# A change to a kernel

A Trainium2 kernel in raw Bass. Each change is traced through the code before it is run; then its result is given, and at the end why.

## The inputs

The reference program's inputs, by name, type and shape:

~~~text
L0_attn_hidden_states: float32 [1, 1024, 512]
L0_attn_Wq_a: float32 [512, 192]
L0_attn_q_a_ln_w: float32 [192]
L0_attn_Wq_b: float32 [192, 6144]
L0_attn_Wkv_a: float32 [512, 128]
L0_attn_kv_a_ln_w: float32 [64]
L0_attn_Wkv_b: float32 [64, 8192]
L0_attn_Wo: float32 [4096, 512]
L0_ffn_gate_w: float32 [1792, 512]
L0_ffn_gate_su: float32 [1792, 4]
L0_ffn_gate_sv: float32 [4, 512]
L0_ffn_up_w: float32 [1792, 512]
L0_ffn_up_su: float32 [1792, 4]
L0_ffn_up_sv: float32 [4, 512]
L0_ffn_down_w: float32 [512, 1792]
L0_ffn_down_su: float32 [512, 4]
L0_ffn_down_sv: float32 [4, 1792]
L1_attn_attn_qkvw: float32 [512, 1536]
L1_attn_attn_qkvb: float32 [1536]
L1_attn_attn_ow: float32 [512, 512]
L1_attn_attn_ob: float32 [512]
L1_ffn_qweight: int32 [512, 512]
L1_ffn_scales: float32 [8192, 1]
L1_ffn_zeros: float32 [8192, 1]
L1_ffn_bias: float32 [512]
~~~

## The kernel

This version passes the check below. Parts that the changes do not touch are left out, as marked.

~~~python
import concourse.bass as bass
from concourse import mybir
from contextlib import ExitStack
F32 = mybir.dt.float32
F32R = mybir.dt.float32r
BF16 = mybir.dt.bfloat16
I32 = mybir.dt.int32
ALU = mybir.AluOpType
ACT = mybir.ActivationFunctionType
AX = mybir.AxisListType
P = 128
S = 1024
D = 512
NT = S // P
ND = D // P
BANK = 512
NHALF = S // BANK
LN_EPS = 1e-5
H = 32
QR, CR = 192, 64
NOPE, ROPE, VD = 128, 64, 128
# ... lines 22 to 30 left out
HD = 16
GROUPS = H // 4
MHA_SCALE = float(HD ** -0.5)
QGROUP = 32
def wait(engine, semaphore, value):
    if isinstance(value, int) and value <= 0:
        return
    engine.wait_ge(semaphore, value)
# ... lines 39 to 47 left out
def norm_block(nc, name, x, hT, ident, project=None, out_dram=None, x_dram=None, scalar_work=None, vector_work=None,
               sync_work=None, projected=None, hT_dram=None):
    with ExitStack() as ctx:
        sem = lambda n: ctx.enter_context(nc.semaphore(f"{name}_{n}"))
        sb = lambda n, s, d=F32: ctx.enter_context(nc.sbuf_tensor(f"{name}_{n}", s, d))
# ... lines 53 to 55 left out
        if hT is not None:
            h_ready, ht_ready, ht_used = sem("h_ready"), sem("ht_ready"), sem("ht_used")
            parts = isinstance(hT, tuple)
# ... lines 59 to 64 left out
        py = [ctx.enter_context(nc.psum_tensor(f"{name}_py{i}", [P, D], F32)) for i in range(2)]
# ... lines 66 to 72 left out
        ahead = int(hT is not None and scalar_work is None)
# ... lines 74 to 96 left out
        def _(act):
# ... lines 98 to 101 left out
            for t in range(NT):
# ... lines 103 to 109 left out
                if hT is not None:
                    act.wait_ge(ht_ready, t + 1)
                    nc.scalar.copy((hT[0] if parts else hT)[:, :, t * P:(t + 1) * P], pt[t % 2][:]
                                   ).then_inc(hT_hi_ready if parts else ht_used, 1)
        @block.vector
        def _(dve):
            done = [0]
            def then(instruction):
                done[0] += 1
                instruction.then_inc(dve_done, 1)
                dve.wait_ge(dve_done, done[0])
# ... lines 121 to 130 left out
            def take_x(t):
                if x_dram is not None:
                    dve.wait_ge(x_in[sum(t >= end for _, end in x_tiles)], 16)
                if project is not None:
                    n = norms * t
                    reciprocal(n)
                    nc.vector.tensor_scalar(yn[:], py[t % 2][:], mv[:, n % 2, 0:1], rstd[:, n % 2:n % 2 + 1],
                                            ALU.subtract, ALU.mult).then_inc(y_used, 1)
# ... lines 139 to 147 left out
            def put_h(t):
                if hT is not None:
# ... lines 150 to 152 left out
                    nc.vector.tensor_scalar(hn[:, t % 2, :], x[:, t, :], mv[:, n % 2, 0:1], rstd[:, n % 2:n % 2 + 1],
                                            ALU.subtract, ALU.mult).then_inc(h_ready, 1)
# ... lines 155 to 201 left out
def front(nc, io, ident, m, pe_scratch, rows_scratch):
    sem = Semaphores(nc, "fr")
    with ExitStack() as ctx:
        sb = lambda n, s, d=F32: ctx.enter_context(nc.sbuf_tensor(f"fr_{n}", s, d))
# ... lines 206 to 213 left out
        raw, qn = sb("raw", [P, NT, QR + CR + ROPE]), sb("qn", [P, NT, QR])
# ... lines 215 to 229 left out
        ps = [ctx.enter_context(nc.psum_tensor(f"fr_ps{i}", [P, BANK], F32)) for i in range(8)]
        pt = [ps[i][:].rearrange("p (k n) -> p k n", k=ND) for i in range(2)]
        down, turn = ps[2:4], ps[4:6]
        pq, turned = ps[0:4], [ps[i][:].rearrange("p (k n) -> p k n", k=4) for i in range(6, 8)]
# ... lines 234 to 247 left out
        half = QR - P
        @block.sync
        def _(sp):
            rows = io["x"].rearrange("(t p) d -> p t d", p=P)
            sp.dma_start(x[:, 0:1, :], rows[:, 0:1, :]).then_inc(x_in[0], 16)
            sp.dma_start(ident[:], io["ident"]).then_inc(ident_in, 16)
            sp.dma_start(x[:, 1:2, :], rows[:, 1:2, :]).then_inc(x_in[1], 16)
            sp.dma_start(w_a[:], io["w_a"]).then_inc(w_a_in, 16)
            for t in range(2, NT, 2):
                sp.dma_start(x[:, t:t + 2, :], rows[:, t:t + 2, :]).then_inc(x_in[1 + t // 2], 16)
# ... lines 258 to 338 left out
        def _(act):
# ... lines 340 to 345 left out
            def take_down(t):
# ... lines 347 to 352 left out
                nc.scalar.copy(raw[:, t, :], down[t % 2][:, 0:QR + CR + ROPE]).then_inc(down_used, 1)
# ... lines 354 to 376 left out
            def take_pe(n):
# ... lines 378 to 381 left out
                nc.scalar.copy(pe_out[:, c % 2, :, tile_of(t)], turned[n % 2]).then_inc(pt_used, 1)
# ... lines 383 to 405 left out
        def _(dve):
            done = [0]
            def then(instruction):
                done[0] += 1
                instruction.then_inc(dve_done, 1)
                dve.wait_ge(dve_done, done[0])
# ... lines 412 to 416 left out
            def put_h(t):
# ... lines 418 to 420 left out
                nc.vector.tensor_scalar(hn[:, t % HN, :], x[:, t, :], mv[:, t, 0:1], ln_rstd[:, t:t + 1],
                                        ALU.subtract, ALU.mult).then_inc(h_ready, 1)
# ... lines 423 to 484 left out
        def _(pool):
            nc.gpsimd.memset(w_pe_lo[half:P, 1, :].bitcast(F32), 0.0).then_inc(pool_done, 1)
            pool.wait_ge(pool_done, 1)
            for n in range(WCUT):
                a, cut = n // (WCUT // 2), H * ROPE // (WCUT // 2)
                rows = slice(0, P if a == 0 else half)
                cols = slice(n % (WCUT // 2) * cut, (n % (WCUT // 2) + 1) * cut)
                pool.wait_ge(w_hi_ready, n + 1)
                nc.gpsimd.tensor_tensor(w_pe_lo[rows, a, cols], w_pe[rows, a, cols], w_pe_hi[rows, a, cols].bitcast(F32),
                                        ALU.subtract).then_inc(w_ready, 1)
# ... lines 495 to 504 left out
def mla_heads(nc, io, ident, m, pe_scratch, r_scratch, a_scratch):
    sem = Semaphores(nc, "mh")
    with ExitStack() as ctx:
        sb = lambda n, s, d=F32: ctx.enter_context(nc.sbuf_tensor(f"mh_{n}", s, d))
# ... lines 509 to 519 left out
        probs = sb("probs", [P, 2, S])
        minus_max = sb("minus_max", [P, 4])
# ... lines 522 to 526 left out
        score_ps = [ctx.enter_context(nc.psum_tensor(f"mh_score{i}", [P, S], F32)) for i in range(2)]
        turn_ps = [ctx.enter_context(nc.psum_tensor(f"mh_turn{i}", [P, 4, P], F32)) for i in range(2)]
        mix_ps = ctx.enter_context(nc.psum_tensor("mh_mix", [P, BANK], F32))
# ... lines 530 to 535 left out
        scores_ready, max_ready, probs_ready = sem("scores_ready"), sem("max_ready"), sem("probs_ready")
# ... lines 537 to 557 left out
        def _(sp):
# ... lines 559 to 565 left out
            def spread_rows(i, half):
# ... lines 567 to 571 left out
                for e in range(2):
                    row = r_scratch[i, half, 4 * e:4 * e + 4, :].rearrange("t q -> (t q)").unsqueeze(0)
                    sp.dma_start(spread[e * CR:(e + 1) * CR, :], row.to_broadcast([CR, BANK])).then_inc(spread_in, 16)
            def store(i, half):
                sp.wait_ge(mix_taken, 2 * i + half + 1)
                tiles = a_scratch[4 * half:4 * half + 4, :, i, :].rearrange("t p q -> p t q")
                sp.dma_start(tiles, mixed[:].rearrange("p (t q) -> p t q", t=4)).then_inc(mixed_out, 16)
# ... lines 579 to 599 left out
        def _(pe):
# ... lines 601 to 622 left out
            def prep_rows(i, half):
                pe.wait_ge(prep_used, row_no(i, half))
                pe.wait_ge(inverse_ready, 2 * i + half + 1)
                nc.tensor.transpose(prep_ps[0:8, 0:P], inverse[:, half, :], ident[:]).then_inc(prep_ready, 1)
            def scores(i, s):
                t, e = divmod(s, 2)
                if s == 0 or s == 8:
                    pe.wait_ge(prep_used, queries_no(i, s // 8) + 1)
                    pe.wait_ge(pe_lo_ready, 4 * i + 2 + s // 4)
                wait(pe, probs_ready, SLOTS * i + s - 1)
                q = slice(t * P, (t + 1) * P)
                for k0, k1, base in score_pieces(t):
                    out, k = score_ps[s % 2][:, base + k0:base + k1], slice(k0, k1)
                    diagonal = k1 == (t + 1) * P
                    nc.tensor.matmul(out, q_hi[:, i % 2, e, q], m["kt_hi"][e][:, k], start=True, stop=False)
                    nc.tensor.matmul(out, q_hi[:, i % 2, e, q], m["kt_lo"][e][:, k], start=False, stop=False)
                    last = nc.tensor.matmul(out, q_lo[:, i % 2, e, q], m["kt_hi"][e][:, k], start=False, stop=not diagonal)
                    if diagonal:
                        last = nc.tensor.matmul(score_ps[s % 2][:, base + k1 - P:base + k1], ident_bf[:], mask[:],
                                                start=False, stop=True)
                last.then_inc(scores_ready, 1)
            def turn(i, s):
                t, e = divmod(s, 2)
                pe.wait_ge(probs_ready, SLOTS * i + s + 1)
                if s >= 8 or e == 0:
                    wait(pe, dve_turned, dve_groups_before(i, s))
                    for j in range(min(t + 1, 4)):
                        last = nc.tensor.transpose(turn_ps[0][:, j, :], probs[:, s % 2, j * P:(j + 1) * P], ident[:])
                    last.then_inc(turns_ready, 1)
                if s >= 8 or e == 1:
                    wait(pe, act_turned, act_groups_before(i, s))
                    for j in range(4 if s >= 8 else 0, t + 1):
                        last = nc.tensor.transpose(turn_ps[1][:, j % 4, :], probs[:, s % 2, j * P:(j + 1) * P], ident[:])
                    last.then_inc(turns_ready, 1)
# ... lines 657 to 715 left out
        def _(act):
# ... lines 717 to 719 left out
            def take_output(i):
                act.wait_ge(prep_ready, output_no(i) + 1)
                nc.scalar.mul(w_hi[:, i, :], prep_ps[:], m["kw2"][:, 0:1]).then_inc(w_out_ready, 1)
            def take_queries(i, half):
                act.wait_ge(prep_ready, queries_no(i, half) + 1)
                for e in range(2):
                    rows = rows_of(e)[0]
                    last = nc.scalar.copy(q_hi[rows, i % 2, e, half_of(half)], prep_ps[rows, :])
                last.then_inc(q_hi_ready, 1)
            def take_rotary(i, e):
                act.wait_ge(pe_in, 16 * (i + 1))
                rows = rows_of(e)[1]
                nc.scalar.copy(q_hi[rows, i % 2, e, :], pe32[rows, :]).then_inc(pe_hi_ready, 1)
# ... lines 733 to 736 left out
            def exp(i, s):
                t, e = divmod(s, 2)
                n = SLOTS * i + s
                act.wait_ge(max_ready, n + 1)
                if n >= 2:
                    act.wait_ge(turns_ready, groups_before(i, s - 1) if s else groups_before(i, 0) - 2)
                base, width = score_pieces(t)[0][2], (t + 1) * P
                nc.scalar.activation(probs[:, s % 2, 0:width], score_ps[s % 2][:, base:base + width], ACT.Exp,
                                     bias=minus_max[:, s % 4:s % 4 + 1],
                                     accum_out=sums[:, i % 2, t // 4, 4 * e + t % 4:4 * e + t % 4 + 1]).then_inc(probs_ready, 1)
            def take_turned(i, s):
                t, e = divmod(s, 2)
                q = slice(t % 4 * P, (t % 4 + 1) * P)
                if s >= 8:
                    act.wait_ge(turns_ready, groups_before(i, s) + 2)
                    wait(act, mix_ready, 2 * i)
                    nc.scalar.copy(high_turned[:, 4:t + 1, e, q], turn_ps[1][:, 0:t - 3, :]).then_inc(act_turned, 1)
                elif e == 1:
                    act.wait_ge(turns_ready, groups_before(i, s) + 1)
                    wait(act, mix_ready, 2 * i - 1)
                    nc.scalar.copy(low_turned[:, 0:t + 1, e, q], turn_ps[1][:, 0:t + 1, :]).then_inc(act_turned, 1)
# ... lines 758 to 788 left out
        def _(dve):
            nc.vector.tensor_copy(mask[:], m["mask"][:]).then_inc(consts, 1)
            nc.vector.tensor_copy(ident_bf[:], ident[:]).then_inc(consts, 1)
# ... lines 792 to 797 left out
            def lower_output(i):
                dve.wait_ge(w_out_ready, i + 1)
                nc.vector.scalar_tensor_tensor(w_lo[:, i, :], prep_ps[:], m["kw2"][:, 0:1], w_hi[:, i, :].bitcast(F32),
                                               ALU.mult, ALU.subtract).then_inc(prep_used, 1)
            def lower_queries(i, half):
                dve.wait_ge(q_hi_ready, 2 * i + half + 1)
                for e in range(2):
                    rows = rows_of(e)[0]
                    place = (rows, i % 2, e, half_of(half))
                    last = nc.vector.tensor_tensor(q_lo[place], prep_ps[rows, :], q_hi[place].bitcast(F32), ALU.subtract)
                last.then_inc(prep_used, 1)
            def take_max(i, s):
                t = s // 2
                dve.wait_ge(scores_ready, SLOTS * i + s + 1)
                base, width = score_pieces(t)[0][2], (t + 1) * P
                nc.vector.reduce_max(minus_max[:, s % 4:s % 4 + 1], score_ps[s % 2][:, base:base + width], AX.X, negate=True
                                     ).then_inc(max_ready, 1)
            def take_turned(i, s):
                t, e = divmod(s, 2)
                q = slice(t % 4 * P, (t % 4 + 1) * P)
                if s >= 8:
                    dve.wait_ge(turns_ready, groups_before(i, s) + 1)
                    wait(dve, mix_ready, 2 * i)
                    nc.vector.tensor_copy(high_turned[:, 0:4, e, q], turn_ps[0][:]).then_inc(dve_turned, 1)
                elif e == 0:
                    dve.wait_ge(turns_ready, groups_before(i, s) + 1)
                    wait(dve, mix_ready, 2 * i - 1)
                    nc.vector.tensor_copy(low_turned[:, 0:t + 1, e, q], turn_ps[0][:, 0:t + 1, :]).then_inc(dve_turned, 1)
            def invert(i, half):
                dve.wait_ge(probs_ready, SLOTS * i + 8 * (half + 1))
# ... lines 828 to 830 left out
            def take_mix(i, half):
# ... lines 832 to 835 left out
                nc.vector.tensor_tensor(mixed[:], mix_ps[:], spread[:], ALU.mult).then_inc(mix_taken, 1)
# ... lines 837 to 872 left out
        def _(pool):
            nc.gpsimd.memset(absorbed_lo[QR - P:P, 1, :].bitcast(F32), 0.0).then_inc(zeroed, 1)
            for i in range(PAIRS):
                pool.wait_ge(pe_hi_ready, 2 * (i + 1))
                for half in range(2):
                    for e in range(2):
                        rows = rows_of(e)[1]
                        place = (rows, i % 2, e, half_of(half))
# ... lines 881 to 890 left out
def mla_output(nc, io, ident, m, a_scratch, x_dram_out, hT_dram, out_dram):
    with ExitStack() as ctx:
        sem = lambda n: ctx.enter_context(nc.semaphore(f"mo_{n}"))
        sb = lambda n, s, d=F32: ctx.enter_context(nc.sbuf_tensor(f"mo_{n}", s, d))
# ... lines 895 to 898 left out
        flat = lambda part, t: part[:, t % 2, :, :].rearrange("p a n -> p (a n)")
# ... lines 900 to 902 left out
        def scalar_work(act, t):
            act.wait_ge(a_loaded[t % 2], 16 * (t // 2 + 1))
            wait(act, used, t - 1)
            nc.scalar.copy(flat(a_hi, t), a_in[:, t % 2, :]).then_inc(a_hi_ready, 1)
# ... lines 907 to 922 left out
def ffn_inner(nc, io, hT_dram, x, d, down_hi, down_lo):
    with ExitStack() as ctx:
        sem = lambda s: ctx.enter_context(nc.semaphore(f"ff_{s}"))
        sb = lambda n, s, dt=F32: ctx.enter_context(nc.sbuf_tensor(f"ff_{n}", s, dt))
# ... lines 927 to 941 left out
        cleared, sides_in, hT_in = sem("cleared"), sem("sides_in"), [sem(f"hT_in{i}") for i in range(NHALF)]
# ... lines 943 to 948 left out
        last = NI // 2 - 1
# ... lines 950 to 958 left out
        def _(pool):
            nc.gpsimd.memset(sides_f[:, RIGHT:SIDES], 0.0).then_inc(cleared, 1)
# ... lines 961 to 963 left out
        def _(sp):
# ... lines 965 to 967 left out
            sp.wait_ge(cleared, 2)
# ... lines 969 to 979 left out
        def _(pe):
            def scales(it, a):
# ... lines 982 to 1002 left out
            pe.wait_ge(hT_ready, NHALF)
# ... lines 1004 to 1042 left out
        def _(dve):
            def scale(it, a):
                dve.wait_ge(w_in[a], 16 * times(it, a))
                wait(dve, scale_ready, it + 1)
                nc.vector.tensor_tensor(w[:, a, :], w[:, a, :], scale_ps[:], ALU.mult).then_inc(scaled, 1)
# ... lines 1048 to 1054 left out
            def join(it, half):
                wait(dve, gated_ready, 2 * it + half + 1)
                wait(dve, up_ready, 2 * it + half + 1)
                nc.vector.tensor_tensor(d[:, bass.ds(it, 1), half_of(half)].rearrange("p a n -> p (a n)"),
                                        gated[:, half, :], up_ps[half][:], ALU.mult).then_inc(d_ready, 1)
            nc.vector.memset(sides_f[:, 0:RIGHT], 0.0).then_inc(cleared, 1)
# ... lines 1061 to 1064 left out
            for half in range(NHALF):
                dve.wait_ge(hT_hi_ready, half + 1)
                nc.vector.tensor_tensor(hT_lo[:, :, half_of(half)], hT[:, :, half_of(half)],
                                        hT_hi[:, :, half_of(half)].bitcast(F32), ALU.subtract).then_inc(hT_ready, 1)
            scale(0, 0)
            lower(0, 0)
            def body(it, a):
                if not is_last(it):
                    scale(it + 1, 1 - a)
                join(it, 0)
                if not is_last(it):
                    lower(it + 1, 1 - a)
                join(it, 1)
            looped(dve, body)
def mha_inputs(nc, io, h, spare, w_hi, w_lo, hi, lo, scratch):
    with ExitStack() as ctx:
        sem = lambda s: ctx.enter_context(nc.semaphore(f"ai_{s}"))
        sb = lambda n, s, dt=F32: ctx.enter_context(nc.sbuf_tensor(f"ai_{n}", s, dt))
# ... lines 1083 to 1086 left out
        ps = [ctx.enter_context(nc.psum_tensor(f"ai_ps{i}", [P, BANK], F32)) for i in range(4)]
# ... lines 1088 to 1092 left out
        NQK = 2 * ND * NHALF
        of = lambda part, c: part[:, ND * c:ND * (c + 1), :]
        @block.sync
        def _(sp):
# ... lines 1097 to 1101 left out
            for n in range(NQK):
                blk, half = divmod(n, NHALF)
                for part, buf, done in ((0, hi, hi_ready), (1, lo, lo_ready)):
                    sp.wait_ge(done, n + 1)
# ... lines 1106 to 1117 left out
        def _(pe):
            for n in range(NQK + NT):
                wait(pe, full_ready, min(n - 3, NQK))
                wait(pe, v_ready, n - 3 - NQK)
                blk, half = divmod(n, NHALF)
# ... lines 1123 to 1134 left out
        def _(act):
# ... lines 1136 to 1140 left out
            for n in range(NQK):
                blk = n // NHALF
# ... lines 1143 to 1146 left out
                nc.scalar.activation(full[:, n % 3, :], ps[n % 4][:], ACT.Identity, bias=bias_qk[:, blk:blk + 1]
                                     ).then_inc(full_ready, 1)
        @block.vector
        def _(dve):
            def lower(c):
                dve.wait_ge(w_hi_ready, c + 1)
                nc.vector.tensor_tensor(of(w_lo, c), w[c], of(w_hi, c).bitcast(F32), ALU.subtract).then_inc(w_ready, 1)
            for v in values:
                nc.vector.memset(v[:, :, HD:2 * HD], 1.0)
            lower(0)
            for n in range(NQK):
                if n in (1, 3):
                    lower((n + 1) // 2)
                dve.wait_ge(full_ready, n + 1)
                if n >= 3:
                    dve.wait_ge(part_out[n % 3], 32 * (n // 3))
                nc.vector.tensor_copy(hi[:, n % 3, :], full[:, n % 3, :]).then_inc(hi_ready, 1)
                dve.wait_ge(hi_ready, n + 1)
                nc.vector.tensor_tensor(lo[:, n % 3, :], full[:, n % 3, :], hi[:, n % 3, :].bitcast(F32), ALU.subtract
                                        ).then_inc(lo_ready, 1)
            dve.wait_ge(bias_in, 32)
            for t in range(NT):
                dve.wait_ge(ready, NQK + t + 1)
                if t >= 2:
                    dve.wait_ge(v_out[t % 2], 16 * (t // 2))
                nc.vector.tensor_tensor(values[t % 2][:, :, 0:HD], ps[(NQK + t) % 4][:].rearrange("p (h r) -> p h r", h=H),
                                        bias_v[:].rearrange("p (h r) -> p h r", h=H), ALU.add).then_inc(v_ready, 1)
def mha_heads(nc, io, ident, scratch, later):
# ... lines 1175 to 1276 stand in the diff
        def _(pool):
            n = [0]
            def then(instruction):
# ... lines 1280 to 1324 stand in the diff
                half, j = divmod(u, NT)
                if u == 0:
                    wait(pe, v_in[a], 16 * (g // DEPTH + 1))
                if j == 0:
# ... lines 1329 to 1379 stand in the diff
                    exp(g, u, 1)
                    if u == 0 and g:
# ... lines 1382 to 1408 stand in the diff
        sb = lambda n, s, dt=F32: ctx.enter_context(nc.sbuf_tensor(f"ar_{n}", s, dt))
        sums, inverse = sb("sums", [H, S]), sb("inverse", [H, S])
        rows_hi, rows_lo = sb("rows_hi", [H, S], F32R), sb("rows_lo", [H, S], F32R)
        select_f, select = sb("select_f", [H, ND, P]), sb("select", [H, ND, P], F32R)
        c = sb("c", [P, ND, S])
        ps = [ctx.enter_context(nc.psum_tensor(f"ar_ps{i}", [P, BANK], F32)) for i in range(4)]
        loads, c_in = sem("loads"), sem("c_in")
        ready, spreads, c_ready, c_hi_ready = (sem(s) for s in ("ready", "spreads", "c_ready", "c_hi_ready"))
        block = ctx.enter_context(nc.Block())
        pieces = [(k, slice(half * BANK, (half + 1) * BANK)) for k in range(ND) for half in range(NHALF)]
        @block.sync
        def _(sp):
            sp.dma_start(sums[:], scratch["ctx"][:, HD, :]).then_inc(loads, 16)
            sp.dma_start(select_f[:], io["select_mha"]).then_inc(loads, 16)
            heads = P // HD
            for k in range(ND):
                for h in range(heads):
                    sp.dma_start(c[h * HD:(h + 1) * HD, k, :], scratch["ctx"][heads * k + h, 0:HD, :]).then_inc(c_in, 16)
        @block.tensor
        def _(pe):
            pe.wait_ge(ready, 4)
            for n, (k, cols) in enumerate(pieces):
                wait(pe, c_ready, n - 3)
                nc.tensor.matmul(ps[n % 4][:], select[:, k, :], rows_hi[:, cols], start=True, stop=False)
                nc.tensor.matmul(ps[n % 4][:], select[:, k, :], rows_lo[:, cols], start=False, stop=True).then_inc(spreads, 1)
        @block.scalar
        def _(act):
# ... lines 1436 to 1443 left out
        def _(dve):
# ... lines 1445 to 1447 left out
            nc.vector.tensor_tensor(rows_lo[:], inverse[:], rows_hi[:].bitcast(F32), ALU.subtract).then_inc(ready, 1)
            dve.wait_ge(c_in, 16 * H)
            def lower(n):
                k, cols = pieces[n]
                dve.wait_ge(c_hi_ready, n + 1)
                nc.vector.tensor_tensor(c_lo[:, k, cols], c[:, k, cols], c_hi[:, k, cols].bitcast(F32), ALU.subtract)
            for n, (k, cols) in enumerate(pieces):
                dve.wait_ge(spreads, n + 1)
                nc.vector.tensor_tensor(c[:, k, cols], c[:, k, cols], ps[n % 4][:], ALU.mult).then_inc(c_ready, 1)
# ... lines 1457 to 1459 left out
def two_layers(nc, io, out_dram, upto=4):
    with ExitStack() as ctx:
        sb = lambda n, s, dt=F32: ctx.enter_context(nc.sbuf_tensor(n, s, dt))
        ident = sb("ident", [P, P])
        x_dram_out = nc.dram_tensor("x_scratch", (S, D), F32, kind="Internal").ap()
        hT_dram = nc.dram_tensor("hT_scratch", (P, ND, S), F32, kind="Internal").ap()
        scratch = {"qk": nc.dram_tensor("qk_scratch", (2, 2 * D, S), F32, kind="Internal").ap(),
                   "rows_01": nc.dram_tensor("rows_01_scratch", (2, 4 * S), F32, kind="Internal").ap(),
                   "ctx": nc.dram_tensor("ctx_scratch", (H, HD + 1, S), F32, kind="Internal").ap(),
                   "v": nc.dram_tensor("v_scratch", (S, H * 2 * HD), F32, kind="Internal").ap()}
        scratch["pe"] = nc.dram_tensor("pe_scratch", (PAIRS, P, S), F32, kind="Internal").ap()
        scratch["inverse"] = nc.dram_tensor("inverse_scratch", (PAIRS, 2, 8, P), F32, kind="Internal").ap()
        scratch["a"] = nc.dram_tensor("a_scratch", (NT, P, PAIRS, P), F32, kind="Internal").ap()
        with ExitStack() as layer:
            sb = lambda n, s, dt=F32: layer.enter_context(nc.sbuf_tensor(n, s, dt))
            m = {"q1_hi": sb("q1_hi", [P, S], F32R), "q1_lo": sb("q1_lo", [P, S], F32R), "q2": sb("q2", [P, S], F32R),
                 "kt_hi": [sb(f"kt_hi{e}", [P, S], F32R) for e in range(2)],
                 "kt_lo": [sb(f"kt_lo{e}", [P, S], F32R) for e in range(2)],
                 "ck": sb("ck", [P, NT, 3 * CR]), "qw1": sb("qw1", [P, 1]), "qw2": sb("qw2", [QR - P, 1]),
                 "kw": sb("kw", [P, 2]), "kw2": sb("kw2", [P, 1]), "mask": sb("mask", [P, P])}
            front(nc, io, ident, m, scratch["pe"], scratch["rows_01"])
# ... lines 1481 to 1483 left out
            mla_heads(nc, io, ident, m, scratch["pe"], scratch["inverse"], scratch["a"])
            mla_output(nc, io, ident, m, scratch["a"], x_dram_out, hT_dram, out_dram if upto == 1 else None)
            if upto == 1:
                return
        x = ctx.enter_context(nc.sbuf_tensor("x", [P, NT, D], F32))
        with ExitStack() as layer:
            sb = lambda n, s, dt=F32: layer.enter_context(nc.sbuf_tensor(n, s, dt))
            d = sb("d", [P, NI, S])
            down_hi, down_lo = sb("down_hi", [P, NI, D], F32R), sb("down_lo", [P, NI, D], F32R)
            ffn_inner(nc, io, hT_dram, x, d, down_hi, down_lo)
            h = (sb("h_hi", [P, ND, S], F32R), sb("h_lo", [P, ND, S], F32R))
# ... lines 1495 to 1499 left out
            def vector_work(dve, t):
                dve.wait_ge(d_hi_ready, t + 1)
                nc.vector.tensor_tensor(d_lo[:, t % 2, :, :], d[:, :, t * P:(t + 1) * P],
                                        d_hi[:, t % 2, :, :].bitcast(F32), ALU.subtract).then_inc(d_lo_ready, 1)
# ... lines 1504 to 1510 left out
            if upto == 2:
                norm_block(nc, "n2", x, None, ident, out_dram=out_dram, **works)
                return
            norm_block(nc, "n2", x, h, ident, **works)
            ring = lambda part: part[:].rearrange("p a k n -> p (a k n)")[:, 0:3 * BANK].rearrange("p (a n) -> p a n", n=BANK)
            mha_inputs(nc, io, h, d, down_hi, down_lo, ring(d_hi), ring(d_lo), scratch)
        with ExitStack() as layer:
            sb = lambda n, s, dt=F32: layer.enter_context(nc.sbuf_tensor(n, s, dt))
            parts = lambda n, shape: [sb(f"{n}_{part}", shape, F32R) for part in ("hi", "lo")]
            later = {"w_out": parts("w_out", [P, ND, D]), "w_lin": parts("w_lin", [P, ND, D]),
# ... lines 1521 to 1540 left out
def layouts(i):
# ... lines 1542 to 1563 left out
    rows = np.arange(P)
# ... lines 1565 to 1587 left out
def kernel(**inputs):
# ... lines 1589 to 1593 left out
    io = {k[3:]: nc.dram_tensor(k, v.shape, mybir.dt.from_np(v.dtype), kind="ExternalInput").ap() for k, v in arrays.items()}
# ... lines 1595 to 1598 left out
~~~

## The check

Each version is built for the chip and then run in the instruction-level simulator with its race detector on. The run must end, and the outputs must be finite and agree with the reference within bounds. A version can fail by a data race, a semaphore race, a deadlock, NaN or inf, wrong values, a read of memory that it has not written, or a refusal by the build. The simulator fills memory that was never written with NaN and refuses most reads of bytes that still belong to an earlier tile. The race detector takes semaphore waits and drains, with what follows from them, as order. Queue order serves between TensorE's matmuls and transposes, except in the row-tile case below; on another engine it does not order a compute instruction's write after an earlier compute instruction's read, whatever the distance. It also counts as data races, when nothing orders them, two engines on one PSUM bank and 32-partition quadrant, reads included; two matmuls from different row tiles of one tiling mode into one bank and quadrant; and two Pool instructions in which different Q7 cores both read or both write the same 16 partitions, the cores being counted from each operand's start partition. A wait on an engine's compute instruction covers its earlier compute instructions. Most reads of SBUF or PSUM bytes last written under another tensor's name are refused, padding included.

## Change 1, to the kernel above

~~~diff
--- before.py
+++ after.py
@@ -1175,102 +1175,96 @@
     with ExitStack() as ctx:
         sem = lambda s: ctx.enter_context(nc.semaphore(f"ah_{s}"))
         sb = lambda n, s, dt=F32: ctx.enter_context(nc.sbuf_tensor(f"ah_{n}", s, dt))
-        MAX_ROW = 3 * HD
+        PARTS = 3 * HD
         DEPTH = 3
-        q_stack = [sb(f"q_stack{i}", [P, 4, S], F32R) for i in range(DEPTH)]
+        NUNIT = NHALF * NT
+        UNITS = GROUPS * NUNIT
+        HALF_MAX = 4 * NT
+        NMAX = NHALF * HALF_MAX
+        TOTAL = NMAX * GROUPS
+        PER_UNIT = NMAX // NUNIT
+        LEAD = 4 * PER_UNIT
+        FIRST = HALF_MAX + 4
+        STACK_DMAS = 12
+        q_stack = [sb(f"q_stack{i}", [P, 2, S], F32R) for i in range(DEPTH)]
         k_stack = [sb(f"k_stack{i}", [P, 2, S], F32R) for i in range(DEPTH)]
         v = [sb(f"v{i}", [P, NT, 4 * 2 * HD]) for i in range(DEPTH)]
         out = sb("out", [P, 2, S])
         raw, codes = sb("raw", [P, ND, D]), sb("codes", [P, ND, D], I32)
         zeros, scales = sb("zeros", [P, ND, D]), sb("scales", [P, ND, D])
         bias_f, ones_f = sb("bias_f", [1, 2, D]), sb("ones_f", [1, P])
-        half_max, row_max = sb("half_max", [P, 2, 4, NT, 2]), sb("row_max", [P, 4 * NT])
-        minus_max = sb("minus_max", [4 * NT, P], F32R)
+        minus_half = sb("minus_half", [P, TOTAL])
+        minus_max = [sb(f"minus_max{i}", [P, 32]) for i in range(NHALF)]
+        rows = [sb(f"rows{i}", [32, P]) for i in range(NHALF)]
         probs = sb("probs", [P, 4, 2 * BANK])
-        ring = [ctx.enter_context(nc.psum_tensor(f"ah_ring{i}", [P, BANK], F32)) for i in range(3)]
+        ring = ctx.enter_context(nc.psum_tensor("ah_ring", [P, 3, BANK], F32))
         score_ps = [ctx.enter_context(nc.psum_tensor(f"ah_score{i}", [P, 2, BANK], F32)) for i in range(2)]
         mix_ps = ctx.enter_context(nc.psum_tensor("ah_mix", [P, BANK], F32))
-        q_clear, k_clear = sem("q_clear"), sem("k_clear")
         ctx_out = [sem(f"ctx_out{i}") for i in range(2)]
         later_in, pool_done = sem("later_in"), sem("pool_done")
         stacks_in = [sem(f"stacks_in{i}") for i in range(DEPTH)]
         v_in = [sem(f"v_in{i}") for i in range(DEPTH)]
-        max_ready, max_taken, row_max_ready, turned, minus_ready, max_row_in = (sem(s) for s in (
-            "max_ready", "max_taken", "row_max_ready", "turned", "minus_ready", "max_row_in"))
+        rows_in = [sem(f"rows_in{i}") for i in range(NHALF)]
+        max_ready, max_taken, cleared, max_joined, rows_ready = (sem(s) for s in (
+            "max_ready", "max_taken", "cleared", "max_joined", "rows_ready"))
         scores_ready, probs_ready, mixed, out_taken = (sem(s) for s in ("scores_ready", "probs_ready", "mixed", "out_taken"))
         block = ctx.enter_context(nc.Block())
-        NUNIT = NHALF * NT
-        NMAX = 4 * NT * 2
-        AHEAD = 3
-        LATE = 4
-        PER_UNIT = NMAX // NUNIT
-        STACK_DMAS = 14
         qk_rows = scratch["qk"].rearrange("part (kind g p c d) s -> part kind g p d c s", kind=2, g=GROUPS, p=2, c=2)
         v_rows = scratch["v"].rearrange("(t p) n -> p t n", p=P)
         rows_01 = scratch["rows_01"].rearrange("n (h s) -> n h s", h=4)
-        def ring_place(g, n):
-            return NMAX * g + n + (g if n >= LATE else max(g - 1, 0))
-        def turn_place(g):
-            return NMAX * (g + 1) + g + (LATE if g + 1 < GROUPS else 0)
-        def free_place(pe, place):
-            if place < 0:
-                return
-            for g in range(GROUPS):
-                if turn_place(g) == place:
-                    pe.wait_ge(minus_ready, g + 1)
-                    return
-            turns = sum(turn_place(g) < place for g in range(GROUPS))
-            pe.wait_ge(max_taken, place - turns + 1)
+        stack_rows = lambda p, count: slice(64 * p, 64 * p + count)
+        def reduction_of(m):
+            return 2 * (m // 3) + m % 3 // 2
         @block.sync
         def _(sp):
             def load(g):
                 a = g % DEPTH
                 wait(sp, scores_ready, 2 * NUNIT * (g - DEPTH + 1))
                 for p in range(2):
-                    for kind, stack, parts in ((0, q_stack[a][:, 2 * p:2 * p + 2, :], (0, 0, 1)), (1, k_stack[a][:], (0, 1, 0))):
+                    for kind, stack, parts in ((0, q_stack[a], (0, 0, 1)), (1, k_stack[a], (0, 1, 0))):
                         for n, part in enumerate(parts):
                             sp.dma_start(stack[64 * p + n * HD:64 * p + (n + 1) * HD, :, :].bitcast(F32),
                                          qk_rows[part, kind, g, p]).then_inc(stacks_in[a], 16)
-                    row = 64 * p + MAX_ROW
-                    sp.dma_start(q_stack[a][row:row + 1, 2 * p:2 * p + 2, :].bitcast(F32), rows_01[0:1, 0:2]
-                                 ).then_inc(stacks_in[a], 16)
                 wait(sp, mixed, NUNIT * (g - DEPTH + 1))
                 sp.dma_start(v[a][:], v_rows[:, :, 4 * g * 2 * HD:4 * (g + 1) * 2 * HD]).then_inc(v_in[a], 16)
             def put_ones(a):
                 for p in range(2):
-                    row = 64 * p + MAX_ROW
+                    row = 64 * p + PARTS
                     sp.dma_start(k_stack[a][row:row + 1, :, :].bitcast(F32), rows_01[1:2, 0:2]).then_inc(stacks_in[a], 16)
-            def put_max(g):
-                a = g % DEPTH
-                wait(sp, minus_ready, g + 1)
-                for p in range(2):
-                    row = 64 * p + MAX_ROW
-                    sp.dma_start(q_stack[a][row:row + 1, 2 * p:2 * p + 2, :].rearrange("p h (t q) -> p (h t) q", q=P).bitcast(F32),
-                                 minus_max[2 * NT * p:2 * NT * (p + 1), :].bitcast(F32)).then_inc(max_row_in, 16)
+            def put_max(g, half):
+                sp.wait_ge(rows_ready, NHALF * g + half + 1)
+                for head in range(4):
+                    p, c = divmod(head, 2)
+                    row = 64 * p + PARTS
+                    sp.dma_start(q_stack[g % DEPTH][row:row + 1, c, half * BANK:(half + 1) * BANK].bitcast(F32),
+                                 rows[half][4 * head:4 * head + 4, :]).then_inc(rows_in[half], 16)
             def store(g):
                 wait(sp, out_taken, NHALF * (g + 1))
                 for n in range(4):
                     sp.dma_start(scratch["ctx"][4 * g + n, :, :], out[32 * n:32 * n + HD + 1, g % 2, :]).then_inc(ctx_out[g % 2], 16)
             for g in range(DEPTH):
-                sp.wait_ge(q_clear, g + 1)
-                sp.wait_ge(k_clear, g + 1)
                 put_ones(g)
                 load(g)
             for dst, src in ((raw, io["o_w"]), (codes, io["qweight"].rearrange("(k p) o -> p k o", p=P)),
                              (bias_f, io["biases"]), (ones_f, io["ones"])):
                 sp.dma_start(dst[:], src).then_inc(later_in, 16)
+            put_max(0, 0)
             for dst, src in ((zeros, io["zeros"]), (scales, io["scales"])):
                 grouped = src.rearrange("(k g) o -> g k o", g=P // QGROUP)
                 for n in range(P // QGROUP):
                     sp.dma_start(dst[n * QGROUP:(n + 1) * QGROUP, :, :],
                                  grouped[n:n + 1, :, :].to_broadcast([QGROUP, ND, D])).then_inc(later_in, 16)
-            put_max(0)
+            put_max(0, 1)
             for g in range(GROUPS):
                 if g + 1 < GROUPS:
-                    put_max(g + 1)
+                    put_max(g + 1, 0)
+                if g:
+                    store(g - 1)
+                if g + 1 < GROUPS:
+                    put_max(g + 1, 1)
                 if g + DEPTH < GROUPS:
                     load(g + DEPTH)
-                store(g)
+            store(GROUPS - 1)
             for a in range(2):
                 sp.wait_ge(ctx_out[a], 64 * GROUPS // 2)
         @block.gpsimd
@@ -1280,45 +1274,47 @@
                 n[0] += 1
                 instruction.then_inc(pool_done, 1)
                 pool.wait_ge(pool_done, n[0])
-            for i in range(DEPTH):
-                nc.gpsimd.memset(k_stack[i][:].bitcast(F32), 0.0).then_inc(k_clear, 1)
             pool.wait_ge(later_in, 16 * (4 + 2 * P // QGROUP))
             nc.gpsimd.tensor_copy(later["ones"][:], ones_f[:])
             then(nc.gpsimd.tensor_copy(later["bias"][0][:], bias_f[:]))
             nc.gpsimd.tensor_tensor(later["bias"][1][:], bias_f[:], later["bias"][0][:].bitcast(F32), ALU.subtract)
-            then(nc.gpsimd.tensor_copy(later["w_out"][0][:], raw[:]))
-            then(nc.gpsimd.tensor_tensor(later["w_out"][1][:], raw[:], later["w_out"][0][:].bitcast(F32), ALU.subtract))
-            then(nc.gpsimd.tensor_copy(raw[:], codes[:]))
-            then(nc.gpsimd.tensor_tensor(raw[:], raw[:], zeros[:], ALU.subtract))
-            then(nc.gpsimd.tensor_tensor(raw[:], raw[:], scales[:], ALU.mult))
-            then(nc.gpsimd.tensor_copy(later["w_lin"][0][:], raw[:]))
-            nc.gpsimd.tensor_tensor(later["w_lin"][1][:], raw[:], later["w_lin"][0][:].bitcast(F32), ALU.subtract)
+            for k in range(ND):
+                then(nc.gpsimd.tensor_copy(later["w_out"][0][:, k, :], raw[:, k, :]))
+                then(nc.gpsimd.tensor_tensor(later["w_out"][1][:, k, :], raw[:, k, :], later["w_out"][0][:, k, :].bitcast(F32),
+                                             ALU.subtract))
+                then(nc.gpsimd.tensor_copy(raw[:, k, :], codes[:, k, :]))
+                then(nc.gpsimd.tensor_tensor(raw[:, k, :], raw[:, k, :], zeros[:, k, :], ALU.subtract))
+                then(nc.gpsimd.tensor_tensor(raw[:, k, :], raw[:, k, :], scales[:, k, :], ALU.mult))
+                then(nc.gpsimd.tensor_copy(later["w_lin"][0][:, k, :], raw[:, k, :]))
+                nc.gpsimd.tensor_tensor(later["w_lin"][1][:, k, :], raw[:, k, :], later["w_lin"][0][:, k, :].bitcast(F32),
+                                        ALU.subtract)
         @block.tensor
         def _(pe):
-            def maximum(g, n):
+            def maximum(m):
+                g, n = divmod(m, NMAX)
+                t, c, half, p = n // 8, n // 4 % 2, n // 2 % 2, n % 2
                 a = g % DEPTH
-                t, head, half = n // 8, n // 2 % 4, n % 2
-                place = ring_place(g, n)
                 if n == 0:
-                    wait(pe, stacks_in[a], 16 * (STACK_DMAS * (g // DEPTH + 1) + 2))
-                free_place(pe, place - 3)
-                nc.tensor.matmul(ring[place % 3][:], q_stack[a][:, head, t * P:(t + 1) * P],
-                                 k_stack[a][:, head % 2, half * BANK:(half + 1) * BANK], start=True, stop=True
-                                 ).then_inc(max_ready, 1)
-            def turn_max(g):
-                place = turn_place(g)
-                free_place(pe, place - 3)
-                wait(pe, row_max_ready, g + 1)
-                nc.tensor.transpose(ring[place % 3][0:4 * NT, 0:P], row_max[:], ident[:]).then_inc(turned, 1)
-            def scores(g, u, pair):
+                    pe.wait_ge(stacks_in[a], 16 * (STACK_DMAS * (g // DEPTH + 1) + 2))
+                return nc.tensor.matmul(ring[:, m % 3, :], q_stack[a][stack_rows(p, PARTS), c, t * P:(t + 1) * P],
+                                        k_stack[a][stack_rows(p, PARTS), c, half * BANK:(half + 1) * BANK], start=True, stop=True)
+            def two_maxima(m):
+                wait(pe, max_taken, reduction_of(m - 3) + 1)
+                maximum(m)
+                maximum(m + 1).then_inc(max_ready, 1)
+            def one_maximum(m):
+                wait(pe, max_taken, reduction_of(m - 3) + 1)
+                maximum(m).then_inc(max_ready, 1)
+            def scores(g, u, c):
                 a = g % DEPTH
                 half, j = divmod(u, NT)
-                if u == 0 and pair == 0:
-                    wait(pe, max_row_in, 32 * (g + 1))
-                wait(pe, probs_ready, 2 * (NUNIT * g + u) + pair - 1)
-                for e in range(2):
-                    last = nc.tensor.matmul(score_ps[pair][:, e, :], k_stack[a][:, e, j * P:(j + 1) * P],
-                                            q_stack[a][:, 2 * pair + e, half * BANK:(half + 1) * BANK], start=True, stop=True)
+                if j == 0 and c == 0:
+                    pe.wait_ge(rows_in[half], 16 * 4 * (g + 1))
+                wait(pe, probs_ready, 2 * (NUNIT * g + u) + c - 1)
+                for p in range(2):
+                    rows = stack_rows(p, PARTS + 1)
+                    last = nc.tensor.matmul(score_ps[c][:, p, :], k_stack[a][rows, c, j * P:(j + 1) * P],
+                                            q_stack[a][rows, c, half * BANK:(half + 1) * BANK], start=True, stop=True)
                 last.then_inc(scores_ready, 1)
             def mix(g, u):
                 a = g % DEPTH
@@ -1329,51 +1325,46 @@
                     wait(pe, out_taken, NHALF * g + half)
                 wait(pe, probs_ready, 2 * (NUNIT * g + u + 1))
                 for head in range(4):
+                    p, c = divmod(head, 2)
                     rows = slice(32 * head, 32 * head + 32)
-                    last = nc.tensor.matmul(mix_ps[rows, :], v[a][:, j, rows],
-                                            probs[:, 2 * (u % 2) + head // 2, (head % 2) * BANK:(head % 2 + 1) * BANK],
+                    last = nc.tensor.matmul(mix_ps[rows, :], v[a][:, j, rows], probs[:, 2 * (u % 2) + c, p * BANK:(p + 1) * BANK],
                                             start=j == 0, stop=j == NT - 1)
                 last.then_inc(mixed, 1)
             done = [0]
             def maxima(upto):
-                while done[0] < min(upto, NMAX * GROUPS):
-                    g, n = divmod(done[0], NMAX)
-                    maximum(g, n)
-                    if n == LATE - 1 and g:
-                        turn_max(g - 1)
-                    done[0] += 1
-            maxima(NMAX + LATE)
+                while done[0] < min(upto, TOTAL):
+                    if done[0] % 3 == 0:
+                        two_maxima(done[0])
+                        done[0] += 2
+                    else:
+                        one_maximum(done[0])
+                        done[0] += 1
+            maxima(FIRST)
             for g in range(GROUPS):
                 for u in range(NUNIT):
-                    ahead = PER_UNIT * (NUNIT * (g + 1) + min(u + AHEAD, u * (NUNIT + AHEAD) // NUNIT + 1 if g == 0 else NUNIT + AHEAD))
+                    n = NUNIT * g + u
+                    upto = min(FIRST + 7 * n, HALF_MAX + LEAD + PER_UNIT * n)
                     scores(g, u, 0)
-                    maxima(ahead + 1)
+                    maxima(upto + 2)
                     scores(g, u, 1)
-                    maxima(ahead + 2)
+                    maxima(upto + 3)
                     if u:
                         mix(g, u - 1)
                     elif g:
                         mix(g - 1, NUNIT - 1)
-                    maxima(ahead + PER_UNIT)
-                    if g == GROUPS - 2 and u == NUNIT - AHEAD:
-                        turn_max(GROUPS - 1)
+                    maxima(upto + 7 if n < 4 else upto + 4)
             mix(GROUPS - 1, NUNIT - 1)
         @block.scalar
         def _(act):
-            def take_turned(g):
-                wait(act, turned, g + 1)
-                wait(act, max_row_in, 32 * g)
-                nc.scalar.mul(minus_max[:], ring[turn_place(g) % 3][0:4 * NT, 0:P], -1.0).then_inc(minus_ready, 1)
             def take_out(g, half):
                 wait(act, mixed, NUNIT * g + NT * (half + 1))
                 wait(act, ctx_out[g % 2], 64 * (g // 2))
                 nc.scalar.copy(out[:, g % 2, half * BANK:(half + 1) * BANK], mix_ps[:]).then_inc(out_taken, 1)
-            def exp(g, u, pair):
-                wait(act, scores_ready, 2 * (NUNIT * g + u) + pair + 1)
+            def exp(g, u, c):
+                wait(act, scores_ready, 2 * (NUNIT * g + u) + c + 1)
                 wait(act, mixed, NUNIT * g + u - 1)
-                nc.scalar.activation(probs[:, 2 * (u % 2) + pair, :], score_ps[pair][:].rearrange("p e n -> p (e n)"),
+                nc.scalar.activation(probs[:, 2 * (u % 2) + c, :], score_ps[c][:].rearrange("p e n -> p (e n)"),
                                      ACT.Exp, scale=MHA_SCALE).then_inc(probs_ready, 1)
-            take_turned(0)
             for g in range(GROUPS):
                 for u in range(NUNIT):
                     exp(g, u, 0)
@@ -1382,27 +1373,52 @@
                         take_out(g - 1, 1)
                     if u == NT:
                         take_out(g, 0)
-                    if u == NUNIT - AHEAD and g + 1 < GROUPS:
-                        take_turned(g + 1)
             take_out(GROUPS - 1, 1)
         @block.vector
         def _(dve):
-            for i in range(DEPTH):
-                nc.vector.memset(q_stack[i][:].bitcast(F32), 0.0).then_inc(q_clear, 1)
-            def take_max(g, n):
-                t, head, half = n // 8, n // 2 % 4, n % 2
-                wait(dve, max_ready, NMAX * g + n + 1)
-                nc.vector.reduce_max(half_max[:, g % 2, head, t, half:half + 1], ring[ring_place(g, n) % 3][:], AX.X
-                                     ).then_inc(max_taken, 1)
-            def join_max(g):
-                wait(dve, turned, g)
-                wait(dve, max_taken, NMAX * (g + 1))
-                flat = half_max[:, g % 2].rearrange("p h t two -> p (h t) two")
-                nc.vector.tensor_tensor(row_max[:], flat[:, :, 0], flat[:, :, 1], ALU.max).then_inc(row_max_ready, 1)
-            for g in range(GROUPS):
-                for n in range(NMAX):
-                    take_max(g, n)
-                join_max(g)
+            def take_two(m):
+                dve.wait_ge(max_ready, reduction_of(m) + 1)
+                nc.vector.reduce_max(minus_half[:, m:m + 2], ring[:, 0:2, :], AX.X, negate=True).then_inc(max_taken, 1)
+            def take_one(m):
+                dve.wait_ge(max_ready, reduction_of(m) + 1)
+                nc.vector.reduce_max(minus_half[:, m:m + 1], ring[:, 2, :], AX.X, negate=True).then_inc(max_taken, 1)
+            def join(b):
+                half = b % NHALF
+                if b < NHALF:
+                    dve.wait_ge(cleared, NHALF)
+                dve.wait_ge(max_taken, reduction_of(HALF_MAX * (b + 1) - 1) + 1)
+                wait(dve, rows_ready, b - 1)
+                halves = minus_half[:, HALF_MAX * b:HALF_MAX * (b + 1)].rearrange("q (t c two p) -> q t c two p", c=2, two=2, p=2)
+                nc.vector.tensor_tensor(minus_max[half][:, 0:16].rearrange("q (p c t) -> q t c p", p=2, c=2),
+                                        halves[:, :, :, 0, :], halves[:, :, :, 1, :], ALU.min).then_inc(max_joined, 1)
+            def turn(b):
+                half = b % NHALF
+                dve.wait_ge(max_joined, b + 1)
+                wait(dve, rows_in[half], 16 * 4 * (b // NHALF))
+                for k in range(4):
+                    quarter = slice(32 * k, 32 * k + 32)
+                    last = nc.vector.transpose(rows[half][:, quarter], minus_max[half][quarter, :])
+                last.then_inc(rows_ready, 1)
+            for half in range(NHALF):
+                nc.vector.memset(minus_max[half][:], 0.0).then_inc(cleared, 1)
+            m, joined, turned = 0, 0, 0
+            while m < TOTAL:
+                if m % 3 == 0:
+                    take_two(m)
+                    m += 2
+                else:
+                    take_one(m)
+                    m += 1
+                if turned < joined:
+                    turn(turned)
+                    turned += 1
+                if m - 2 >= HALF_MAX * (joined + 1):
+                    join(joined)
+                    joined += 1
+            for b in range(turned, NHALF * GROUPS):
+                if b >= joined:
+                    join(b)
+                turn(b)
 def mha_ratios(nc, io, scratch, c_hi, c_lo):
     with ExitStack() as ctx:
         sem = lambda s: ctx.enter_context(nc.semaphore(f"ar_{s}"))
~~~

### Trace

1. Hunks in order.
- Setup: `q_stack` becomes [P,2,S]; `minus_half` [P,512], two `minus_max` [P,32], two `rows` [32,P]; `ring` becomes one tensor of 3 banks; new `rows_in`, `cleared`, `max_joined`, `rows_ready`; both clears go.
- SP: 12 stack DMAs per load, `put_max` per query half, stores moved later.
- Pool: k memsets go; weight work is split by k.
- PE: matmuls on 48 or 49 rows at partition 0 or 64; maxima in twos and ones; new lead schedule.
- ACT: `take_turned` goes; score tile index is c.
- DVE: negated maxima, `join`, 32x32 transposes.

2. Constants: NUNIT=16, HALF_MAX=32, NMAX=64, TOTAL=512, PER_UNIT=4, LEAD=16, FIRST=36. PSUM: ring 3, scores 4, mix 1, so 8 banks. SBUF shrinks: q stacks save 24 KiB per partition, against about 3.25 KiB of new buffers.

3. Without the memsets, is unwritten SBUF read? `maximum` reads `stack_rows(p, PARTS)`: partitions 0-47 and 64-111, exactly the three parts of 16 rows that `load` writes for both c. `scores` reads 49 rows. Row 48/112 of k comes from `put_ones`, of q from `put_max`. Rows 49-63 are never named. The count 16*(12*(g//3+1)+2) is 224 for g=0: 12 loads plus 2 ones. It agrees.

4. Row tiles: p=0 and p=1 are different row tiles. Bank m%3 was last written by m-3, of opposite parity and so the other row tile. Queue order does not serve there. `two_maxima(3)` waits for reduction_of(0)+1=1; m+1=4 reuses bank 1 from m=1, whose reduction is also 0. `one_maximum(5)` waits for reduction_of(2)+1=2. First trips: m=0 gives -1, m=2 gives 0, both skipped properly. Last: 510%3=0, so `two_maxima(510)` ends at 512, with reduction index 340 and count 341. Each reuse goes through a DVE read that itself waited on PE. In scores, bank (c,p) always has the same p, and `probs_ready` 2n+c-1 is exactly exp(n-1,c). Closed.

5. Do the DVE and PE share a bank? `take_two` reads banks 0 and 1 while PE may write bank 2; the next write to 0 waits for `max_taken`. The Trainium skill's rule on guarding PSUM by bank × quadrant is met. The increment sits on the second matmul only; the skill states that matmuls complete in program order, so it covers the first.

6. Index meaning: n = 8t+4c+2half+p. The join view `(t c two p)` over 32 columns matches, with t 0-3 being one query half. The minimum over key halves of negated maxima is the negated row maximum. Output column 8p+4c+t is 4*head+t with head=2p+c. After the transposes, row 4*head+t holds 128 queries, and `rows[half][4*head:4*head+4, :]` flattens to t*128+q, matching the 512 columns of q. In `mix`, `probs[..., 2*(u%2)+c, p*BANK...]` follows score_ps[c][:,p]; v columns follow head. The row maximum is no longer rounded to float32r before its DMA. Could that alter values? The same offset applies to every key of a query, and the normalisation cancels it.

7. Join and turn ordering. `join(0)` waits for `cleared` 2, covering the memset of columns 16-31 too, and for `max_taken` reduction_of(31)+1=22. `turn` waits for `max_joined`. `join(b)` overwrites what `turn(b-2)` read, guarded by `rows_ready` b-1. `turn(b)` overwrites `rows[half]` after `rows_in[half]` 64*(b//2), the four DMAs of the preceding group. `put_max` waits for `rows_ready` 2g+half+1. Can later DMAs satisfy an earlier `rows_in` wait? The next group's four cannot start until a turn that waited for all earlier ones, so no.

8. WAR on q row 48: `put_max(g)` follows `load(g)` on SP, which waited for scores_ready 32(g-2), all of group g-3. Maxima of g-3 are earlier on PE and thereby covered. The write of row 48 does not touch the rows maxima read.

9. Deadlock at the start: `maxima(36)` ends with m=35. DVE: take_two(33) makes m=35, 33>=32, join(0); then take_one(35), turn(0). Both exist before `scores(0,0,0)`. SP reaches `put_max(0,0)` without earlier blocking waits, since the loads' thresholds are at most 0.

10. Half 1: join(1) at m=66, turn(1) after take_two(66), so 68 maxima are needed. Schedule: n=3 goes to 57+7=64, n=4 to 68, n=7 to 80; `scores` at n=8 is safe. In general n=8b has at least 48+32b maxima against about 32b+37 needed. Last: n=116 has upto 512, before n=120 needs turn(15). DVE leaves its loop with joined 15, and the tail runs join(15), turn(15).

11. SP cycle: iteration g does put_max(g+1,0), store(g-1), put_max(g+1,1), load(g+3). Middle trip g=1: put_max(2,0) needs about 165 maxima, reached near n=30; store(0) needs out_taken 2, given around n=16; put_max(2,1) needs about 197, near n=38; load(4) needs scores_ready 64, past by then, and mixed 32, given at n=32. Maxima of group 4 begin at m=256, near n=52. No cycle. `take_out(2,0)` needs store(0), already issued. The last store(7) follows put_max's end; ctx_out totals 4*64=256 each.

12. Operands: the join has 3 free dims, fitting the three 3-D patterns in the Trainium skill, and both inputs start at partition 0. Transposes are 32x32 SBUF to SBUF with one input each, starting in quadrant k and landing in quadrant 0; the skill's 32x32 limit is met, and every column of the input was written. The `put_max` DMA pairs [1,512] with [4,128]: equal counts, different shapes. The earlier version paired [1,16,128] with [16,128]; whether the builder takes the new pair is not printed, which remains a small doubt. Rows 64-112 begin at a legal row-tile start.

13. Pool: each k slice has a `then` after each dependent step; the last subtract reads raw[:,k], which the next trip does not write. All operands of these slices start at partition 0, so cores match. Removed `take_turned` took its ring places and waits with it; no remaining line names them.

14. Weighing: no fault found in ordering, counts or indices. The riskiest new access is the ring reuse across alternating row tiles, closed by `wait(pe, max_taken, reduction_of(m - 3) + 1)`. The residue is a build refusal over the DMA shapes or the float32 DVE transpose. The forecast is a pass.

Verdict before the run: it passes the check (chance of passing: 77 in 100).

### Result

The version passed the check.

## Why change 1 passed

A near version deadlocked:

~~~text
DeadlockException: Deadlock detected!
simulate(): machine quiescent with 5 timeline(s) still parked — deadlock:
  The program has branches, so an instruction said to be still to come may never run.
  Core 0: DVE is stuck at I-16323 (EventSemaphore, just before kernel.py:1392): ah_max_taken (Sem175) is 341 and must be >= 342. Everything found on this core that adds to it has run; DVE I-16321 (TensorReduce, kernel.py:1381) is the last in program order.
  Core 0: PE is stuck at I-14599 (EventSemaphore, just before kernel.py:1316): ah_rows_in1 (Sem173) is 448 and must be >= 512. SP I-12312 (DMACopy, kernel.py:1239) would add 16, but SP is stuck at it; 3 more instructions would add to it.
[cut]
~~~

From that version to this one (the hunks that bear on the fault; 3 others are left out):

~~~diff
--- before.py
+++ after.py
@@ -1214,6 +1214,6 @@
         rows_01 = scratch["rows_01"].rearrange("n (h s) -> n h s", h=4)
         stack_rows = lambda p, count: slice(64 * p, 64 * p + count)
-        def reductions_before(m):
-            return 2 * (m // 3) + (m % 3 + 1) // 2
+        def reduction_of(m):
+            return 2 * (m // 3) + m % 3 // 2
         @block.sync
         def _(sp):
@@ -1387,5 +1387,5 @@
                 if b < NHALF:
                     dve.wait_ge(cleared, NHALF)
-                dve.wait_ge(max_taken, reductions_before(HALF_MAX * (b + 1) - 1) + 1)
+                dve.wait_ge(max_taken, reduction_of(HALF_MAX * (b + 1) - 1) + 1)
                 wait(dve, rows_ready, b - 1)
                 halves = minus_half[:, HALF_MAX * b:HALF_MAX * (b + 1)].rearrange("q (t c two p) -> q t c two p", c=2, two=2, p=2)
~~~

The easiest place to break is the count at the end of the maxima. TOTAL is 512, and the loop takes maxima in groups of three: one `take_two`, one `take_one`. 510 of them give 340 reductions, and the closing `take_two(510)` gives one more, 341 in all. `join(15)` waits on maximum 511, with 511 = 3·170 + 1. `reduction_of(511)` is 340 + 1//2 = 340, so the wait asks for 341, which is met.

The near version used `(m % 3 + 1) // 2`, which gives 341 for 511 and a wait of 342. The message says so: `ah_max_taken` is 341 and must be >= 342, with everything that adds to it already run. PE then waits for `ah_rows_in1` 512 at 448, because the last `put_max` needs the `rows_ready` that follows `join(15)`.

The two formulas differ only where m % 3 is 1. The waits in `two_maxima`, `one_maximum`, `take_two` and `take_one` use remainders 0 and 2, so they keep their values. The earlier joins run only when `m - 2 >= HALF_MAX * (joined + 1)`, with later reductions already issued, so a count one too high was harmless there.

The rule, from the code and the message: a wait may not ask for more increments than the program makes.

On a chip. No chip run of this version is shown, and a pass in the simulator leaves that open.

The trace in hindsight. The forecast was right. Step 4 gives the last reduction "reduction index 340 and count 341", the count that `join(15)` asks for; the last reuse of a ring bank, in `two_maxima(510)`, waits only for 339. Step 7 is false in "`max_taken` reduction_of(31)+1=22": 31 is 3·10 + 1, so `reduction_of(31)` is 20 and the wait is 21. 22 is what the near version's formula gives. Step 10 named the tail's `join(15)` but did not work out its wait, 341 against 341 available, the one `join` wait with no slack. The pass settles the doubts in steps 12 and 14: the builder took the `put_max` DMA shapes and the float32 DVE transpose.

To carry over. When one semaphore counts reductions that cover unequal groups, compute the wait for the last element, with its remainder, and compare it with the total number of increments; earlier waits can hide an off-by-one behind later work.
